# Reworked start-up, pool layout and background pacing of the fused selective-scan and FFN kernel

A Trainium2 kernel in Tile, reviewed for correctness before it was run.

## The reference

~~~python
import numpy as np
import jax
import jax.numpy as jnp
def _softmax(x, axis=-1):
    return jax.nn.softmax(x, axis=axis)
def _gelu(x):
    return jax.nn.gelu(x, approximate=True)
def _silu(x):
    return jax.nn.silu(x)
def _sigmoid(x):
    return jax.nn.sigmoid(x)
def _layernorm(x, axis=-1, eps=1e-05):
    m = jnp.mean(x, axis=axis, keepdims=True)
    v = jnp.var(x, axis=axis, keepdims=True)
    return (x - m) / jnp.sqrt(v + eps)
def _scatter_add(tgt, idx, src, axis=0):
    return tgt.at[idx].add(src)
def _segment_sum(src, seg, n):
    return jax.ops.segment_sum(src, seg, n)
kernel_name = 'mk_seq_postln_d1_jaxref_r4_f91004'
def setup_inputs(seed: int=0):
    np.random.seed(seed)
    _w = jnp.asarray
    def _L0_attn_setup():
        import jax, jax.numpy as jnp
        import numpy as np
        B_SZ, L, D, N, R = (2, 512, 512, 128, 128)
        key = jax.random.key(seed)
        ks = jax.random.split(key, 8)
        s = lambda k, shape: jax.random.normal(k, shape, jnp.float32) * 0.02
        return {'x': jax.random.normal(ks[0], (B_SZ, L, D), jnp.float32), 'norm_w': jnp.ones((D,), jnp.float32), 'select_proj_w': s(ks[1], (D, D)), 'select_proj_b': jnp.zeros((D,), jnp.float32), 'select_gate': jnp.ones((D,), jnp.float32), 'x_proj_w': s(ks[2], (R + 2 * N, D)), 'dt_proj_w': s(ks[3], (D, R)), 'dt_proj_b': jnp.zeros((D,), jnp.float32), 'A_log': s(ks[4], (D, N)), 'D_param': jnp.ones((D,), jnp.float32), 'out_proj_w': s(ks[5], (D, D))}
    _L0_attn_in = _L0_attn_setup()
    def _L0_ffn_setup():
        import jax, jax.numpy as jnp
        import numpy as np
        DIM_IN = 512
        DIM_HIDDEN = 2048
        key = jax.random.key(seed)
        k_x, k_g, k_u, k_d = jax.random.split(key, 4)
        s_in = 1.0 / np.sqrt(DIM_IN)
        s_hid = 1.0 / np.sqrt(DIM_HIDDEN)
        x = jax.random.normal(k_x, (4, 512, DIM_IN), dtype=jnp.float32)
        w_gate = jax.random.uniform(k_g, (DIM_HIDDEN, DIM_IN), jnp.float32, -s_in, s_in)
        w_up = jax.random.uniform(k_u, (DIM_HIDDEN, DIM_IN), jnp.float32, -s_in, s_in)
        w_down = jax.random.uniform(k_d, (DIM_IN, DIM_HIDDEN), jnp.float32, -s_hid, s_hid)
        return {'x': x, 'w_gate': w_gate, 'w_up': w_up, 'w_down': w_down}
    _L0_ffn_in = _L0_ffn_setup()
    _d = {'L0_attn_x': _L0_attn_in['x'], 'L0_attn_norm_w': _L0_attn_in['norm_w'], 'L0_attn_select_proj_w': _L0_attn_in['select_proj_w'], 'L0_attn_select_proj_b': _L0_attn_in['select_proj_b'], 'L0_attn_select_gate': _L0_attn_in['select_gate'], 'L0_attn_x_proj_w': _L0_attn_in['x_proj_w'], 'L0_attn_dt_proj_w': _L0_attn_in['dt_proj_w'], 'L0_attn_dt_proj_b': _L0_attn_in['dt_proj_b'], 'L0_attn_A_log': _L0_attn_in['A_log'], 'L0_attn_D_param': _L0_attn_in['D_param'], 'L0_attn_out_proj_w': _L0_attn_in['out_proj_w'], 'L0_ffn_w_gate': _L0_ffn_in['w_gate'], 'L0_ffn_w_up': _L0_ffn_in['w_up'], 'L0_ffn_w_down': _L0_ffn_in['w_down']}
    _x0 = _d['L0_attn_x']
    _d['L0_attn_x'] = jax.random.normal(jax.random.fold_in(jax.random.key(seed), 1), (2, 1024, 512), dtype=_x0.dtype)
    del _x0
    return _d
def reference(L0_attn_x, L0_attn_norm_w, L0_attn_select_proj_w, L0_attn_select_proj_b, L0_attn_select_gate, L0_attn_x_proj_w, L0_attn_dt_proj_w, L0_attn_dt_proj_b, L0_attn_A_log, L0_attn_D_param, L0_attn_out_proj_w, L0_ffn_w_gate, L0_ffn_w_up, L0_ffn_w_down):
    def _L0_attn_ref(x, norm_w, select_proj_w, select_proj_b, select_gate, x_proj_w, dt_proj_w, dt_proj_b, A_log, D_param, out_proj_w):
        import jax, jax.numpy as jnp
        import numpy as np
        B_SZ, L, D, N, R = (2, 512, 512, 128, 128)
        xn = x * jax.lax.rsqrt(jnp.mean(x * x, axis=-1, keepdims=True) + 1e-06) * norm_w
        mask = jax.nn.sigmoid((xn @ select_proj_w.T + select_proj_b) * select_gate)
        xn = xn * mask
        xp = xn @ x_proj_w.T
        delta = xp[..., :R]
        B_ssm = xp[..., R:R + N]
        C_ssm = xp[..., R + N:]
        delta = jax.nn.softplus(delta @ dt_proj_w.T + dt_proj_b)
        A = -jnp.exp(A_log)
        def step(h, inp):
            dt, bt, ct, xt = inp
            h = jnp.exp(dt[:, :, None] * A) * h + (dt * xt)[:, :, None] * bt[:, None, :]
            y = jnp.einsum('bdn,bn->bd', h, ct)
            return (h, y)
        h0 = jnp.zeros((x.shape[0], D, N), x.dtype)
        xs = (jnp.moveaxis(delta, 1, 0), jnp.moveaxis(B_ssm, 1, 0), jnp.moveaxis(C_ssm, 1, 0), jnp.moveaxis(xn, 1, 0))
        _, ys = jax.lax.scan(step, h0, xs)
        y = jnp.moveaxis(ys, 0, 1)
        return (y + x * D_param) @ out_proj_w.T
    def _L0_ffn_ref(x, w_gate, w_up, w_down):
        import jax, jax.numpy as jnp
        import numpy as np
        DIM_IN = 512
        DIM_HIDDEN = 2048
        gate = jnp.einsum('bsd,hd->bsh', x, w_gate)
        up = jnp.einsum('bsd,hd->bsh', x, w_up)
        gated = jax.nn.silu(gate) * up
        return jnp.einsum('bsh,dh->bsd', gated, w_down)
    x = L0_attn_x
    x = _layernorm(x + _L0_attn_ref(x, L0_attn_norm_w, L0_attn_select_proj_w, L0_attn_select_proj_b, L0_attn_select_gate, L0_attn_x_proj_w, L0_attn_dt_proj_w, L0_attn_dt_proj_b, L0_attn_A_log, L0_attn_D_param, L0_attn_out_proj_w), axis=-1)
    x = _layernorm(x + _L0_ffn_ref(x, L0_ffn_w_gate, L0_ffn_w_up, L0_ffn_w_down), axis=-1)
    return x
_drawn_inputs = setup_inputs
def setup_inputs(seed=0):
    import zlib
    import numpy as np
    out = dict(_drawn_inputs(seed))
    spreads = {'L0_attn_norm_w': (1.0, 0.2),
     'L0_attn_select_proj_b': (0.0, 0.8),
     'L0_attn_select_gate': (1.0, 0.6),
     'L0_attn_dt_proj_b': (0.0, 0.8),
     'L0_attn_D_param': (1.0, 0.2)}
    factors = {'L0_attn_dt_proj_w': 8.0, 'L0_attn_A_log': 38.692}
    for name, (base, spread) in spreads.items():
        noise = np.random.default_rng([zlib.crc32(name.encode()), seed]).standard_normal(out[name].shape)
        drawn = base * np.exp(spread * noise) if base else spread * noise
        out[name] = jnp.asarray(drawn.astype(out[name].dtype))
    for name, factor in factors.items():
        out[name] = (out[name] * factor).astype(out[name].dtype)
    return out
~~~

## The kernel before

This version passed the check below.

~~~python
from contextlib import ExitStack
import concourse.bass as bass
import concourse.tile as tile
from concourse import mybir
from concourse.bass import ts
from concourse.masks import make_identity
from concourse._compat import with_exitstack
FP = mybir.dt.float32
AF = mybir.ActivationFunctionType
ALU = mybir.AluOpType
PSUM = bass.MemoryType.PSUM
DRAM = bass.MemoryType.DRAM
P = 128
S = 32
TC = 256
ROUNDS = ((), (0, 1, 2), (), (), (3, 4, 5), (), (), (6, 7))
PARTS = (4, 0, 3, 3, 0, 3, 3, 0)
RMS_EPS = 1e-6
LN_EPS = 1e-5
V_NORM, V_SELB, V_GATE, V_DTB = range(4)
@with_exitstack
def kernel_body(
    ctx: ExitStack,
    tc: tile.TileContext,
    x: bass.AP,
    x_q: bass.AP,
    x_t: bass.AP,
    vecs: bass.AP,
    d_q: bass.AP,
    a_log: bass.AP,
    a_log_t: bass.AP,
    sel_t: bass.AP,
    xp_t: bass.AP,
    dtw_t: bass.AP,
    out_q: bass.AP,
    wgu_s: bass.AP,
    wd_s: bass.AP,
    out: bass.AP,
):
    nc = tc.nc
    ctx.enter_context(tc.manual_schedule())
    nc.scalar.preload_act_table_set("natural_log_exp_and_others")
    B, L, D = out.shape
    NTT = B * L // P
    N = a_log.shape[2]
    R = dtw_t.shape[0]
    NF = wgu_s.shape[0]
    NM = D // P
    NH = NF // 2
    NJ = TC // P
    HD = D // 2
    NSB = L // S
    NS = B * NSB
    SPC = TC // S
    NC = B * L // TC
    assert N == P and R == P and NM == 4
    xf = x.flatten_outer_dims().rearrange("(c p) d -> c p d", p=P)
    of = out.flatten_outer_dims().rearrange("(c p) d -> c p d", p=P)
    const = ctx.enter_context(tc.tile_pool(name="const", bufs=1))
    small = ctx.enter_context(tc.tile_pool(name="small", bufs=2))
    dram = ctx.enter_context(tc.tile_pool(name="dram", bufs=1, space=DRAM))
    dt0_d = dram.tile([NS, D], FP, name="dt0_d")
    u_d = dram.tile([B * L, D], FP, name="u_d")
    b_d = dram.tile([B * L, N], FP, name="b_d")
    ident = const.tile([P, P], FP, name="ident")
    make_identity(nc, ident)
    ones = const.tile([P, P], FP, name="ones")
    nc.gpsimd.memset(ones, 1.0)
    eps_r = const.tile([P, 1], FP, name="eps_r")
    nc.gpsimd.memset(eps_r, RMS_EPS)
    eps_l = const.tile([P, 1], FP, name="eps_l")
    nc.gpsimd.memset(eps_l, LN_EPS)
    hot = const.tile([P, S], FP, name="hot")
    nc.gpsimd.tensor_copy(hot, ident[:, 0:S])
    for g in range(1, 4):
        nc.gpsimd.tensor_tensor(hot, hot, ident[:, ts(g, S)], ALU.add)
    pick = const.tile([P, 4], FP, name="pick")
    nc.gpsimd.tensor_copy(pick, hot[:, 0:4])
    for g in range(1, 8):
        nc.gpsimd.tensor_tensor(pick, pick, hot[:, ts(g, 4)], ALU.add)
    main = tc.alloc_tile_pool(name="main", bufs=1)
    vec = main.tile([P, 4, NM], FP, name="vec")
    gate_b = main.tile([P, NM], FP, name="gate_b")
    neg = main.tile([P, 2, NM], FP, name="neg")
    a_t = main.tile([P, NM, N], FP, name="a_t")
    a_n = main.tile([P, D], FP, name="a_n")
    dq = main.tile([P, NM], FP, name="dq")
    out_w = main.tile([P, NM, D], FP, name="out_w")
    sel_w = main.tile([P, NM, D], FP, name="sel_w")
    xp_w = main.tile([P, NM, R + 2 * N], FP, name="xp_w")
    dt_w = main.tile([P, D], FP, name="dt_w")
    a_sb = main.tile([P, 3, 32, S], FP, name="a_sb")
    cz = [main.tile([P, 288], FP, name=f"cz{i}") for i in range(3)]
    pre_pool = tc.alloc_tile_pool(name="pre", bufs=1)
    step_pool = tc.alloc_tile_pool(name="step", bufs=2)
    half_pool = tc.alloc_tile_pool(name="half", bufs=2)
    post_pool = tc.alloc_tile_pool(name="post", bufs=1)
    ffn_pool = tc.alloc_tile_pool(name="ffn", bufs=1)
    ps_y = tc.alloc_tile_pool(name="ps_y", bufs=1, space=PSUM)
    ps_m = tc.alloc_tile_pool(name="ps_m", bufs=1, space=PSUM)
    ps_bu = tc.alloc_tile_pool(name="ps_bu", bufs=2, space=PSUM)
    ps_a = tc.alloc_tile_pool(name="ps_a", bufs=2, space=PSUM)
    x_tr = x_t.rearrange("(k p) t -> p k t", p=P)
    first_xT = pre_pool.tile([P, NM, TC], FP, tag="xT", name="xT_0")
    nc.sync.dma_start(first_xT, x_tr[:, :, 0:TC])
    nc.sync.dma_start(vec, vecs)
    nc.sync.dma_start(sel_w, sel_t.rearrange("(k p) e -> p k e", p=P))
    nc.sync.dma_start(xp_w, xp_t.rearrange("(k p) e -> p k e", p=P))
    nc.sync.dma_start(dt_w, dtw_t)
    nc.sync.dma_start(a_t, a_log)
    nc.sync.dma_start(a_n, a_log_t)
    nc.sync.dma_start(dq, d_q)
    nc.sync.dma_start(out_w, out_q.rearrange("(k p) e -> p k e", p=P))
    nc.gpsimd.memset(a_sb, 0.0)
    for t in cz:
        nc.gpsimd.memset(t, 0.0)
    def col(group, m):
        return vec[:, group, m : m + 1]
    for t in (a_t, a_n):
        nc.scalar.activation(t, t, AF.Exp)
        nc.gpsimd.tensor_scalar_mul(t, t, -1.0)
    nc.gpsimd.tensor_tensor(gate_b, vec[:, V_SELB, :], vec[:, V_GATE, :], ALU.mult)
    nc.gpsimd.tensor_scalar_mul(neg[:, 0, :], vec[:, V_GATE, :], -1.0)
    nc.gpsimd.tensor_scalar_mul(neg[:, 1, :], gate_b, -1.0)
    made = {}
    bank_pool = [ps_m]
    def misc(name):
        return bank_pool[0].tile([P, 512], FP, tag="m", name=name)
    def pre(c):
        if c == 0:
            xT = first_xT
        else:
            xT = pre_pool.tile([P, NM, TC], FP, tag="xT", name=f"xT_{c}")
            nc.sync.dma_start(xT, x_tr[:, :, ts(c, TC)])
        rms = pre_pool.tile([P, TC], FP, tag="rms", name=f"rms_{c}")
        low = pre_pool.tile([P, TC], FP, tag="low", name=f"low_{c}")
        dt = pre_pool.tile([P, NM, TC], FP, tag="dt", name=f"dt_{c}", bufs=2)
        u = pre_pool.tile([P, NM, TC], FP, tag="u", name=f"u_{c}")
        c_sb = pre_pool.tile([P, TC], FP, tag="c_sb", name=f"c_sb_{c}", bufs=2)
        made[c] = dt, c_sb
        xn = xT
        def matmuls(ps, w, m, rhs):
            for k in range(NM):
                nc.tensor.matmul(
                    ps[:, 0:TC], w[:, k, ts(m, P)], rhs[:, k, :],
                    start=(k == 0), stop=(k == NM - 1),
                )
                yield "H" if k + 1 < NM else "E"
        yield "E"
        yield "E"
        yield "E"
        nc.scalar.activation(u, xT, AF.Square)
        yield "P"
        ps = misc(f"ss_{c}")
        for k in range(NM):
            nc.tensor.matmul(
                ps[:, 0:TC], ones, u[:, k, :], start=(k == 0), stop=(k == NM - 1)
            )
            yield "H" if k + 1 < NM else "E"
        nc.scalar.activation(rms, ps[:, 0:TC], AF.Ln, bias=eps_r, scale=1.0 / D)
        nc.scalar.activation(rms, rms, AF.Exp, scale=-0.5)
        yield "E"
        for m in range(NM):
            nc.scalar.activation(xT[:, m, :], xT[:, m, :], AF.Copy, scale=col(V_NORM, m))
        yield "E"
        nc.gpsimd.tensor_tensor(
            xn, xT, rms.unsqueeze(1).to_broadcast([P, NM, TC]), ALU.mult
        )
        yield "E"
        yield "P"
        for m in range(NM):
            ps = misc(f"sel_{c}_{m}")
            yield from matmuls(ps, sel_w, m, xn)
            nc.scalar.activation(
                u[:, m, :], ps[:, 0:TC], AF.Relu,
                bias=neg[:, 1, m : m + 1], scale=neg[:, 0, m : m + 1],
            )
            nc.scalar.activation(
                dt[:, m, :], ps[:, 0:TC], AF.Abs, bias=gate_b[:, m : m + 1], scale=col(V_GATE, m)
            )
            yield "P" if m + 1 < NM else "E"
        yield from softplus(dt, u)
        nc.scalar.activation(dt, dt, AF.Exp, scale=-1.0)
        yield "E"
        nc.gpsimd.tensor_tensor(xn, xn, dt, ALU.mult)
        yield "E"
        yield "P"
        for g, dst in ((0, low), (2, c_sb)):
            ps = misc(f"xp_{c}_{g}")
            yield from matmuls(ps, xp_w, g, xn)
            nc.scalar.copy(dst, ps[:, 0:TC])
            yield "P"
        ps = misc(f"b_{c}")
        for j in range(NJ):
            for k in range(NM):
                nc.tensor.matmul(
                    ps[:, ts(j, N)], xn[:, k, ts(j, P)], xp_w[:, k, R : R + N],
                    start=(k == 0), stop=(k == NM - 1),
                )
            yield "H" if j + 1 < NJ else "E"
        bt = pre_pool.tile([P, NJ, N], FP, tag="bt", name=f"bt_{c}")
        nc.scalar.copy(bt, ps[:, 0:TC].rearrange("p (j n) -> p j n", j=NJ))
        nc.sync.dma_start(b_d[ts(c, TC), :].rearrange("(j p) n -> p j n", p=P), bt)
        yield "P"
        for a in range(0, NM, 2):
            ps = misc(f"z_{c}_{a}")
            for m in (a, a + 1):
                nc.tensor.matmul(
                    ps[:, ts(m - a, TC)], dt_w[:, ts(m, P)], low, start=True, stop=True
                )
                yield "H" if m == a else "E"
            for m in (a, a + 1):
                z = ps[:, ts(m - a, TC)]
                nc.scalar.activation(u[:, m, :], z, AF.Relu, bias=col(V_DTB, m))
                nc.scalar.activation(dt[:, m, :], z, AF.Abs, bias=col(V_DTB, m))
            yield "P" if a == 0 else "E"
        yield from softplus(dt, u)
        nc.gpsimd.tensor_tensor(u, dt, xn, ALU.mult)
        yield "E"
        for j in range(NJ):
            yield "P"
            ps = misc(f"uT_{c}_{j}")
            for m in range(NM):
                nc.tensor.transpose(ps[:, ts(m, P)], u[:, m, ts(j, P)], ident)
                if m == 1:
                    yield "H"
            yield "E"
            t = pre_pool.tile([P, D], FP, tag="row", name=f"uT_{c}_{j}")
            nc.scalar.copy(t, ps)
            nc.sync.dma_start(u_d[c * TC + j * P : c * TC + (j + 1) * P, :], t)
        yield "P"
        ps = misc(f"t0_{c}")
        for m in range(NM):
            nc.tensor.matmul(
                ps[0:SPC, ts(m, P)],
                dt[:, m, :].rearrange("p (s t) -> p s t", t=S)[:, :, 0], ident,
                start=True, stop=True,
            )
        yield "E"
        t = pre_pool.tile([P, D], FP, tag="row", name=f"t0_{c}")
        nc.scalar.copy(t[0:SPC, :], ps[0:SPC, :])
        nc.sync.dma_start(dt0_d[ts(c, SPC), :], t[0:SPC, :])
    def softplus(a, r):
        nc.scalar.activation(a, a, AF.Exp, scale=-1.0)
        yield "E"
        nc.scalar.activation(a, a, AF.Ln, bias=ones[:, 0:1])
        yield "E"
        nc.gpsimd.tensor_tensor(a, a, r, ALU.add)
        yield "E"
    def toks(st):
        return ts(st % SPC, S)
    prepared, carried, dus, ddts, hs, ys = {}, {}, {}, {}, {}, {}
    def load(st):
        ub = step_pool.tile([P, 2, P], FP, tag="ub", name=f"ub_{st}")
        rows = u_d[ts(st, S), :].rearrange("t (m g c) -> g t m c", g=4, c=32)
        for g in range(4):
            nc.sync.dma_start(
                ub[ts(g, S), 0, :].rearrange("t (m c) -> t m c", c=32), rows[g]
            )
            nc.sync.dma_start(ub[ts(g, S), 1, :], b_d[ts(st, S), :])
        prepared[st] = ub
        nc.gpsimd.tensor_copy(
            cz[st % 3][:, 28:284].rearrange("p (b w) -> p b w", w=32)[:, :, 0:4],
            made[st // SPC][1][:, toks(st)].rearrange("p (b t) -> p b t", t=4),
        )
        cd = step_pool.tile([P, D], FP, tag="cd", name=f"cd_{st}")
        nc.sync.dma_start(cd, dt0_d[st : st + 1, :].to_broadcast([P, D]))
        carried[st] = cd
    def carry_a(st):
        cd = carried[st]
        nc.gpsimd.tensor_tensor(cd, a_n, cd, ALU.mult)
        nc.scalar.activation(cd, cd, AF.Exp)
    def carry_h(st, i):
        if st % NSB == 0:
            return
        cd = carried[st].rearrange("p (b i e) -> p b i e", i=2, e=16)[:, :, i, :]
        last = hs[2 * (st - 1) + i][:, :, S - 1].rearrange("p (b e) -> p b e", e=16)
        nc.gpsimd.tensor_tensor(cd, cd, last, ALU.mult)
    def diag(j, part):
        h, a = j // 2, 2 * (j % 2)
        if h >= 2 * NS:
            return
        st, i = divmod(h, 2)
        name, m = divmod(part, 2)
        shape = [P, 2, 16, S]
        if name == 0:
            if m == 0:
                ddts[j] = half_pool.tile(shape, FP, tag="ddt", name=f"ddt_{j}")
            nc.gpsimd.tensor_tensor(
                ddts[j][:, m, :, :],
                made[st // SPC][0][:, a + m, toks(st)].unsqueeze(1).to_broadcast([P, 16, S]),
                hot[:, ts(i, 16)].unsqueeze(2).to_broadcast([P, 16, S]),
                ALU.mult,
            )
        else:
            if m == 0:
                dus[j] = half_pool.tile(shape, FP, tag="du", name=f"du_{j}")
            uv = prepared[st][:, 0, :].rearrange("p (m i e) -> p m i e", i=2, e=16)[:, :, i, :]
            nc.gpsimd.tensor_tensor(
                dus[j][:, m, :, :],
                uv[:, a + m, :].unsqueeze(2).to_broadcast([P, 16, S]),
                hot.unsqueeze(1).to_broadcast([P, 16, S]),
                ALU.mult,
            )
    NG = NS * 16
    def place(k):
        h, r = divmod(k, 8)
        m, pair = divmod(r, 2)
        return h, m, pair
    def decay_mm(k, b):
        h, m, pair = place(k)
        g = 2 * pair + b
        ps = ps_a.tile([P, 16, S], FP, tag="a", name=f"a_{k}_{b}")
        nc.tensor.matmul(
            ps, a_t[ts(g, 32), m, :], ddts[k // 4][ts(g, 32), m % 2, :, :],
            start=True, stop=True,
        )
        return ps
    def decay_exp(k, b, ps):
        nc.scalar.activation(
            a_sb[:, k % 3, ts(b, 16), 1:], ps[:, :, 1:], AF.Exp
        )
    def y_round(h, b):
        st, i = divmod(h, 2)
        if i == 0 and b == 0:
            ys[st] = ps_y.tile([P, 512], FP, tag="y", name=f"y_{st}")
        at = 28 + 28 * b
        for m in range(NM):
            nc.tensor.matmul(
                ys[st][ts(m, 32), ts(i, 256)], cz[st % 3][:, at : at + 32],
                hs[h][:, ts(m, 64), ts(b, 4)],
                start=(i == 0 and b == 0), stop=(i == 1 and b == 7),
                skip_group_check=True,
            )
    def y_out(st):
        tt, s = divmod(st, 4)
        if s == 0:
            yrs[tt] = post_pool.tile([P, 4, P], FP, tag="yr", name=f"yr_{tt}")
        yc = post_pool.tile([P, P, 4], FP, tag="yc", name=f"yc_{st}")
        nc.scalar.copy(yc, ys.pop(st).rearrange("p (q t) -> p q t", t=4))
        nc.gpsimd.tensor_tensor(yc, yc, pick.unsqueeze(1).to_broadcast([P, P, 4]), ALU.mult)
        nc.gpsimd.tensor_tensor(yc[:, :, 0:2], yc[:, :, 0:2], yc[:, :, 2:4], ALU.add)
        nc.gpsimd.tensor_tensor(yrs[tt][:, s, :], yc[:, :, 0], yc[:, :, 1], ALU.add)
        if s == 3:
            work.add(post(tt), front=True)
    yrs = {}
    def post(tt):
        zT = post_pool.tile([P, NM, P], FP, tag="zT", name=f"zT_{tt}")
        nc.sync.dma_start(zT, x_q.rearrange("(m p) t -> p m t", p=P)[:, :, ts(tt, P)])
        yield "E"
        yield "E"
        nc.gpsimd.tensor_tensor(zT, zT, dq.unsqueeze(2).to_broadcast([P, NM, P]), ALU.mult)
        yield "E"
        yield "P"
        ps = misc(f"zT_{tt}")
        for s in range(4):
            nc.tensor.transpose(ps[:, ts(s, P)], yrs[tt][:, s, :], ident)
            if s == 1:
                yield "H"
        yield "E"
        z = zT.rearrange("p m (s t) -> p s m t", t=S)
        nc.vector.tensor_tensor(
            z, z, ps.rearrange("p (s m t) -> p s m t", m=NM, t=S), ALU.add
        )
        x1 = post_pool.tile([P, D], FP, tag="x1", name=f"x1_{tt}", bufs=4)
        nc.sync.dma_start(x1, xf[tt])
        yield "P"
        ps = misc(f"op_{tt}")
        for half in (slice(0, 256), slice(256, 512)):
            for k in range(NM):
                nc.tensor.matmul(
                    ps[:, half], zT[:, k, :], out_w[:, k, half], start=(k == 0), stop=(k == NM - 1)
                )
                yield "H" if half.start == 0 or k + 1 < NM else "E"
        nc.vector.tensor_tensor(x1, x1, ps, ALU.add)
        yield "E"
        yield from normalize(x1, f"a{tt}")
        x1s.append(x1)
        if tt % NJ == NJ - 1:
            work.add(ffn(tt // NJ))
    def normalize(t, name):
        mv = stats_of(t, name)
        yield "E"
        rstd = deviation_of(mv, name)
        yield "E"
        nc.gpsimd.tensor_scalar(t, t, mv[:, 0:1], rstd, ALU.subtract, ALU.mult)
    x1s = []
    def ffn(c):
        rows = x1s[NJ * c : NJ * c + NJ]
        pieces = []
        def fetch(n):
            while len(pieces) < min(n, 2 * (NH + 4)):
                part, i = divmod(len(pieces), NH + 4)
                t = ffn_pool.tile([P, 2 * D], FP, tag="w", name=f"w_{c}_{part}_{i}", bufs=4)
                if i < NH:
                    nc.sync.dma_start(t, wgu_s[part * NH + i])
                else:
                    nc.sync.dma_start(t, wd_s[part, i - NH])
                pieces.append(t)
        fetch(2)
        x1T = ffn_pool.tile([P, NM, TC], FP, tag="x1T", name=f"x1T_{c}")
        for j in range(NJ):
            yield "P"
            ps = misc(f"x1T_{c}_{j}")
            for m in range(NM):
                nc.tensor.transpose(ps[:, ts(m, P)], rows[j][:, ts(m, P)], ident)
                if m == 1:
                    yield "H"
            yield "E"
            nc.scalar.copy(x1T[:, :, ts(j, P)], ps.rearrange("p (m t) -> p m t", t=P))
        for part in range(2):
            hid = ffn_pool.tile([P, NH, TC], FP, tag="hid", name=f"hid_{c}_{part}")
            ready = []
            for f in range(NH):
                at = part * (NH + 4) + f
                fetch(at + 3)
                w = pieces[at].rearrange("p (a k h) -> p a k h", a=2, k=NM)
                yield "P"
                ps = misc(f"gu_{c}_{part}_{f}")
                for a in range(2):
                    for k in range(NM):
                        nc.tensor.matmul(
                            ps[:, ts(a, TC)], w[:, a, k, :], x1T[:, k, :],
                            start=(k == 0), stop=(k == NM - 1),
                        )
                        yield "E" if a and k + 1 == NM else "H"
                gu = ffn_pool.tile([P, 2, TC], FP, tag="gu", name=f"gu_{c}_{part}_{f}", bufs=2)
                nc.scalar.copy(gu, ps.rearrange("p (a t) -> p a t", a=2))
                work.add(silu(gu, hid[:, f, :], f"{c}_{part}_{f}", ready), front=True)
            while len(ready) < NH:
                yield "E"
            for half in range(2):
                at = part * (NH + 4) + NH + 2 * half
                fetch(at + 2)
                for j in range(NJ):
                    yield "P"
                    ps = misc(f"d_{c}_{part}_{half}_{j}")
                    for f in range(NH):
                        w = pieces[at + f // 4].rearrange("p (f d) -> p f d", f=4)
                        nc.tensor.matmul(
                            ps[:, 0:HD], hid[:, f, ts(j, P)], w[:, f % 4, :],
                            start=(f == 0), stop=(f == NH - 1),
                        )
                        yield "H" if f + 1 < NH else "E"
                    row = rows[j][:, ts(half, HD)]
                    nc.vector.tensor_tensor(row, row, ps[:, 0:HD], ALU.add)
                    if part and half:
                        work.add(last(NJ * c + j, rows[j]))
                fetch(at + 4)
    def silu(gu, dst, name, ready):
        e = ffn_pool.tile([P, TC], FP, tag="e", name=f"e_{name}", bufs=2)
        g = gu[:, 0, :]
        nc.gpsimd.tensor_scalar_max(g, g, -80.0)
        nc.gpsimd.tensor_tensor(gu[:, 1, :], g, gu[:, 1, :], ALU.mult)
        yield "E"
        nc.scalar.activation(e, g, AF.Exp, scale=-1.0)
        nc.scalar.activation(e, e, AF.Ln, bias=ones[:, 0:1])
        nc.scalar.activation(e, e, AF.Exp, scale=-1.0)
        nc.gpsimd.tensor_tensor(dst, gu[:, 1, :], e, ALU.mult)
        ready.append(dst)
    def last(tt, row):
        yield "E"
        yield from normalize(row, f"f{tt}")
        nc.sync.dma_start(of[tt], row)
    def stats_of(t, name):
        stats = small.tile([P, 6], FP, tag="stats", name=f"stats_{name}")
        mv = small.tile([P, 2], FP, tag="mv", name=f"mv_{name}")
        nc.vector.bn_stats(stats, t)
        nc.vector.bn_aggr(mv, stats)
        return mv
    def deviation_of(mv, name):
        rstd = small.tile([P, 1], FP, tag="rstd", name=f"rstd_{name}")
        nc.scalar.activation(rstd, mv[:, 1:2], AF.Ln, bias=eps_l)
        nc.scalar.activation(rstd, rstd, AF.Exp, scale=-0.5)
        return rstd
    class Work:
        def __init__(self):
            self.gens, self.holder = [], None
        def add(self, gen, front=False):
            item = [gen, next(gen)]
            self.gens.insert(0, item) if front else self.gens.append(item)
            return item
        def step(self, item):
            kind = next(item[0], None)
            if kind is None:
                self.gens.remove(item)
            item[1] = kind
        def others(self):
            for item in list(self.gens):
                if item[1] == "E":
                    if self.holder is item:
                        self.holder = None
                    self.step(item)
        def tensor(self):
            if self.holder is not None:
                if self.holder[1] != "H":
                    return False
                self.step(self.holder)
                return True
            for item in self.gens:
                if item[1] == "P":
                    self.holder = item
                    self.step(item)
                    return True
            return False
        def finish(self, item):
            while item in self.gens:
                self.others()
                self.tensor()
    work = Work()
    def run(gen):
        for _ in gen:
            pass
    run(pre(0))
    load(0)
    carry_a(0)
    for part in range(4):
        diag(0, part)
    diag(1, 0)
    for b in range(2):
        decay_exp(0, b, decay_mm(0, b))
    pres, credit = {}, 0
    for k in range(NG):
        h, m, pair = place(k)
        st, i = divmod(h, 2)
        r = k % 8
        work.others()
        if r == 0:
            hs[h] = half_pool.tile([P, 256, S], FP, tag="h", name=f"h_{h}")
            if i == 1 and st:
                y_out(st - 1)
            if i == 0:
                if st % SPC == 0 and st // SPC + 1 < NC:
                    pres[st // SPC + 1] = work.add(pre(st // SPC + 1), front=True)
                if st + 1 < NS:
                    if (st + 1) % SPC == 0:
                        work.finish(pres[(st + 1) // SPC])
                    load(st + 1)
        bu = ps_bu.tile([P, 32, S], FP, tag="bu", name=f"bu_{k}")
        nxt = []
        for b in range(2):
            g = 2 * pair + b
            nc.tensor.matmul(
                bu[:, ts(b, 16), :], prepared[st][ts(g, 32), 1, :],
                dus[k // 4][ts(g, 32), m % 2, :, :],
                start=True, stop=True,
            )
            if k + 1 < NG:
                nxt.append(decay_mm(k + 1, b))
        if nxt:
            decay_exp(k + 1, 0, nxt[0])
        if st % NSB:
            left = carried[st].rearrange("p (b i e) -> p b i e", i=2, e=16)
            first = bu[:, :, 0].rearrange("p (b e) -> p b e", e=16)
            at = 4 * m + 2 * pair
            nc.vector.tensor_tensor(first, first, left[:, at : at + 2, i, :], ALU.add)
        if nxt:
            decay_exp(k + 1, 1, nxt[1])
        nc.vector.tensor_tensor_scan(
            hs[h][:, ts(r, 32), :].rearrange("p q t -> p (q t)"),
            a_sb[:, k % 3, :, :].rearrange("p q t -> p (q t)"),
            bu.rearrange("p q t -> p (q t)"),
            0.0, ALU.mult, ALU.add,
        )
        if h:
            for b in ROUNDS[r]:
                y_round(h - 1, b)
        credit = min(credit + PARTS[r], 6)
        while PARTS[r] and credit > 0 and work.tensor():
            credit -= 1
        j, r4 = divmod(k, 4)
        if r4 == 3:
            diag(j + 2, 0)
        else:
            diag(j + 1, r4 + 1)
        if r == 1:
            if i == 0 and st:
                carry_h(st, 1)
            if i == 1 and st + 1 < NS:
                carry_h(st + 1, 0)
        if r == 5 and i == 0 and st + 1 < NS:
            carry_a(st + 1)
    for j in range(8):
        y_round(2 * NS - 1, j)
    y_out(NS - 1)
    ps_a.release()
    ps_bu.release()
    bank_pool[0] = tc.alloc_tile_pool(name="ps_m2", bufs=6, space=PSUM)
    while work.gens:
        work.others()
        work.tensor()
    for pool in (
        bank_pool[0], ps_m, ps_y, ffn_pool, post_pool, half_pool, step_pool, pre_pool, main
    ):
        pool.release()
def _laid_out(i):
    import numpy as np
    a = {k: np.asarray(v) for k, v in i.items()}
    d, n = a["L0_attn_A_log"].shape
    x = a["L0_attn_x"]
    def columns(v):
        return v.reshape(d // P, P).T
    q = np.arange(d).reshape(d // P, 4, 2, 16).transpose(0, 2, 1, 3).reshape(-1)
    gu = np.stack([a["L0_ffn_w_gate"], a["L0_ffn_w_up"]])
    gu = gu.reshape(2, -1, P, d // P, P).transpose(1, 4, 0, 3, 2).reshape(-1, P, 2 * d)
    wd = a["L0_ffn_w_down"].T.reshape(2, 2, 4, P, 2, d // 2)
    wd = wd.transpose(0, 4, 1, 3, 2, 5).reshape(2, 4, P, 2 * d)
    vecs = np.stack(
        [
            columns(a["L0_attn_norm_w"]),
            columns(a["L0_attn_select_proj_b"]),
            columns(a["L0_attn_select_gate"]),
            columns(a["L0_attn_dt_proj_b"]),
        ],
        axis=1,
    )
    return {
        "x": x,
        "x_q": x.reshape(-1, d).T[q],
        "x_t": x.reshape(-1, d).T,
        "vecs": vecs,
        "d_q": columns(a["L0_attn_D_param"][q]),
        "a_log": a["L0_attn_A_log"].reshape(d // P, P, n).transpose(1, 0, 2),
        "a_log_t": a["L0_attn_A_log"].T,
        "sel_t": a["L0_attn_select_proj_w"].T,
        "xp_t": a["L0_attn_x_proj_w"].T,
        "dtw_t": a["L0_attn_dt_proj_w"].T,
        "out_q": a["L0_attn_out_proj_w"].T[q],
        "wgu_s": gu,
        "wd_s": wd,
    }
def kernel(**inputs):
    import numpy as _np
    import concourse.bacc as _bacc
    import concourse.tile as _tile
    from concourse import mybir as _mybir
    from concourse.bass_utils import run_bass_kernel_spmd as _run
    nc = _bacc.Bacc("TRN2", target_bir_lowering=False, num_devices=1)
    arrays, args = {}, []
    for name, a in _laid_out(inputs).items():
        a = _np.ascontiguousarray(a)
        arrays[f"in_{name}_dram"] = a
        args.append(nc.dram_tensor(f"in_{name}_dram", a.shape, _mybir.dt.from_np(a.dtype), kind="ExternalInput").ap())
    shape = arrays["in_x_dram"].shape
    args.append(nc.dram_tensor("out_0_dram", shape, _mybir.dt.float32, kind="ExternalOutput").ap())
    with _tile.TileContext(nc) as tc:
        kernel_body(tc, *args)
    r = _run(nc, [arrays], core_ids=[0])
    return r.results[0]["out_0_dram"]
~~~

## The change

The change shortens the head and tail of the kernel and smooths the background work between scan steps. The first chunk's preparation borrows six PSUM banks, splits its GpSimd passes in halves and starts the first load early; the negation of the decay matrix moves into the `scale=-1.0` of the exponentials. FFN blocks now run strictly one after another and stream weight pieces from one ordered list, and layer-norm's last step moves to ScalarE. After the scan, the scan pools are freed for a double-buffered `hid`, so both gate/up halves can precede the down projection.

~~~diff
--- before.py
+++ after.py
@@ -90,17 +90,17 @@
     xp_w = main.tile([P, NM, R + 2 * N], FP, name="xp_w")
     dt_w = main.tile([P, D], FP, name="dt_w")
     a_sb = main.tile([P, 3, 32, S], FP, name="a_sb")
     cz = [main.tile([P, 288], FP, name=f"cz{i}") for i in range(3)]
+    post_pool = tc.alloc_tile_pool(name="post", bufs=1)
+    ffn_pool = tc.alloc_tile_pool(name="ffn", bufs=1)
     pre_pool = tc.alloc_tile_pool(name="pre", bufs=1)
     step_pool = tc.alloc_tile_pool(name="step", bufs=2)
     half_pool = tc.alloc_tile_pool(name="half", bufs=2)
-    post_pool = tc.alloc_tile_pool(name="post", bufs=1)
-    ffn_pool = tc.alloc_tile_pool(name="ffn", bufs=1)
     ps_y = tc.alloc_tile_pool(name="ps_y", bufs=1, space=PSUM)
     ps_m = tc.alloc_tile_pool(name="ps_m", bufs=1, space=PSUM)
-    ps_bu = tc.alloc_tile_pool(name="ps_bu", bufs=2, space=PSUM)
-    ps_a = tc.alloc_tile_pool(name="ps_a", bufs=2, space=PSUM)
+    bank_pool = [tc.alloc_tile_pool(name="ps_m0", bufs=6, space=PSUM)]
+    hid_pool = [ffn_pool]
     x_tr = x_t.rearrange("(k p) t -> p k t", p=P)
     first_xT = pre_pool.tile([P, NM, TC], FP, tag="xT", name="xT_0")
     nc.sync.dma_start(first_xT, x_tr[:, :, 0:TC])
     nc.sync.dma_start(vec, vecs)
@@ -115,16 +115,15 @@
     for t in cz:
         nc.gpsimd.memset(t, 0.0)
     def col(group, m):
         return vec[:, group, m : m + 1]
-    for t in (a_t, a_n):
-        nc.scalar.activation(t, t, AF.Exp)
-        nc.gpsimd.tensor_scalar_mul(t, t, -1.0)
     nc.gpsimd.tensor_tensor(gate_b, vec[:, V_SELB, :], vec[:, V_GATE, :], ALU.mult)
     nc.gpsimd.tensor_scalar_mul(neg[:, 0, :], vec[:, V_GATE, :], -1.0)
     nc.gpsimd.tensor_scalar_mul(neg[:, 1, :], gate_b, -1.0)
+    def decay():
+        for t in (a_t, a_n):
+            nc.scalar.activation(t, t, AF.Exp)
     made = {}
-    bank_pool = [ps_m]
     def misc(name):
         return bank_pool[0].tile([P, 512], FP, tag="m", name=name)
     def pre(c):
         if c == 0:
@@ -162,12 +161,15 @@
         yield "E"
         for m in range(NM):
             nc.scalar.activation(xT[:, m, :], xT[:, m, :], AF.Copy, scale=col(V_NORM, m))
         yield "E"
-        nc.gpsimd.tensor_tensor(
-            xn, xT, rms.unsqueeze(1).to_broadcast([P, NM, TC]), ALU.mult
-        )
-        yield "E"
+        if c == 0:
+            decay()
+        for a in (slice(0, 2), slice(2, 4)):
+            nc.gpsimd.tensor_tensor(
+                xn[:, a, :], xT[:, a, :], rms.unsqueeze(1).to_broadcast([P, 2, TC]), ALU.mult
+            )
+            yield "E"
         yield "P"
         for m in range(NM):
             ps = misc(f"sel_{c}_{m}")
             yield from matmuls(ps, sel_w, m, xn)
@@ -181,10 +183,11 @@
             yield "P" if m + 1 < NM else "E"
         yield from softplus(dt, u)
         nc.scalar.activation(dt, dt, AF.Exp, scale=-1.0)
         yield "E"
-        nc.gpsimd.tensor_tensor(xn, xn, dt, ALU.mult)
-        yield "E"
+        for a in (slice(0, 2), slice(2, 4)):
+            nc.gpsimd.tensor_tensor(xn[:, a, :], xn[:, a, :], dt[:, a, :], ALU.mult)
+            yield "E"
         yield "P"
         for g, dst in ((0, low), (2, c_sb)):
             ps = misc(f"xp_{c}_{g}")
             yield from matmuls(ps, xp_w, g, xn)
@@ -214,10 +217,11 @@
                 nc.scalar.activation(u[:, m, :], z, AF.Relu, bias=col(V_DTB, m))
                 nc.scalar.activation(dt[:, m, :], z, AF.Abs, bias=col(V_DTB, m))
             yield "P" if a == 0 else "E"
         yield from softplus(dt, u)
-        nc.gpsimd.tensor_tensor(u, dt, xn, ALU.mult)
-        yield "E"
+        for a in (slice(0, 2), slice(2, 4)):
+            nc.gpsimd.tensor_tensor(u[:, a, :], dt[:, a, :], xn[:, a, :], ALU.mult)
+            yield "E"
         for j in range(NJ):
             yield "P"
             ps = misc(f"uT_{c}_{j}")
             for m in range(NM):
@@ -227,8 +231,12 @@
             yield "E"
             t = pre_pool.tile([P, D], FP, tag="row", name=f"uT_{c}_{j}")
             nc.scalar.copy(t, ps)
             nc.sync.dma_start(u_d[c * TC + j * P : c * TC + (j + 1) * P, :], t)
+            if c == 0 and j == 0:
+                load(0)
+                diag(0, 0)
+                diag(0, 1)
         yield "P"
         ps = misc(f"t0_{c}")
         for m in range(NM):
             nc.tensor.matmul(
@@ -244,10 +252,11 @@
         nc.scalar.activation(a, a, AF.Exp, scale=-1.0)
         yield "E"
         nc.scalar.activation(a, a, AF.Ln, bias=ones[:, 0:1])
         yield "E"
-        nc.gpsimd.tensor_tensor(a, a, r, ALU.add)
-        yield "E"
+        for m in (slice(0, 2), slice(2, 4)):
+            nc.gpsimd.tensor_tensor(a[:, m, :], a[:, m, :], r[:, m, :], ALU.add)
+            yield "E"
     def toks(st):
         return ts(st % SPC, S)
     prepared, carried, dus, ddts, hs, ys = {}, {}, {}, {}, {}, {}
     def load(st):
@@ -262,15 +271,18 @@
         nc.gpsimd.tensor_copy(
             cz[st % 3][:, 28:284].rearrange("p (b w) -> p b w", w=32)[:, :, 0:4],
             made[st // SPC][1][:, toks(st)].rearrange("p (b t) -> p b t", t=4),
         )
-        cd = step_pool.tile([P, D], FP, tag="cd", name=f"cd_{st}")
-        nc.sync.dma_start(cd, dt0_d[st : st + 1, :].to_broadcast([P, D]))
-        carried[st] = cd
+        if st % NSB:
+            cd = step_pool.tile([P, D], FP, tag="cd", name=f"cd_{st}")
+            nc.sync.dma_start(cd, dt0_d[st : st + 1, :].to_broadcast([P, D]))
+            carried[st] = cd
     def carry_a(st):
+        if st % NSB == 0:
+            return
         cd = carried[st]
         nc.gpsimd.tensor_tensor(cd, a_n, cd, ALU.mult)
-        nc.scalar.activation(cd, cd, AF.Exp)
+        nc.scalar.activation(cd, cd, AF.Exp, scale=-1.0)
     def carry_h(st, i):
         if st % NSB == 0:
             return
         cd = carried[st].rearrange("p (b i e) -> p b i e", i=2, e=16)[:, :, i, :]
@@ -317,9 +329,9 @@
         )
         return ps
     def decay_exp(k, b, ps):
         nc.scalar.activation(
-            a_sb[:, k % 3, ts(b, 16), 1:], ps[:, :, 1:], AF.Exp
+            a_sb[:, k % 3, ts(b, 16), 1:], ps[:, :, 1:], AF.Exp, scale=-1.0
         )
     def y_round(h, b):
         st, i = divmod(h, 2)
         if i == 0 and b == 0:
@@ -381,24 +393,34 @@
     def normalize(t, name):
         mv = stats_of(t, name)
         yield "E"
         rstd = deviation_of(mv, name)
-        yield "E"
-        nc.gpsimd.tensor_scalar(t, t, mv[:, 0:1], rstd, ALU.subtract, ALU.mult)
-    x1s = []
+        off = small.tile([P, 1], FP, tag="off", name=f"off_{name}")
+        yield "E"
+        nc.gpsimd.tensor_scalar(off, mv[:, 0:1], rstd, -1.0, ALU.mult, ALU.mult)
+        nc.scalar.activation(t, t, AF.Identity, bias=off, scale=rstd)
+    x1s, finished = [], [0]
     def ffn(c):
         rows = x1s[NJ * c : NJ * c + NJ]
+        order = ["g0", "g1", "d0", "d1"] if hid_pool[0] is not ffn_pool else ["g0", "d0", "g1", "d1"]
+        sources = []
+        for what in order:
+            part = int(what[1])
+            if what[0] == "g":
+                sources += [wgu_s[part * NH + i] for i in range(NH)]
+            else:
+                sources += [wd_s[part, i] for i in range(4)]
         pieces = []
         def fetch(n):
-            while len(pieces) < min(n, 2 * (NH + 4)):
-                part, i = divmod(len(pieces), NH + 4)
-                t = ffn_pool.tile([P, 2 * D], FP, tag="w", name=f"w_{c}_{part}_{i}", bufs=4)
-                if i < NH:
-                    nc.sync.dma_start(t, wgu_s[part * NH + i])
-                else:
-                    nc.sync.dma_start(t, wd_s[part, i - NH])
-                pieces.append(t)
-        fetch(2)
+            while len(pieces) < min(n, len(sources)):
+                i = len(pieces)
+                pieces.append(
+                    ffn_pool.tile([P, 2 * D], FP, tag="w", name=f"w_{c}_{i}", bufs=4)
+                )
+                nc.sync.dma_start(pieces[i], sources[i])
+        while finished[-1] < c:
+            yield "E"
+        fetch(3)
         x1T = ffn_pool.tile([P, NM, TC], FP, tag="x1T", name=f"x1T_{c}")
         for j in range(NJ):
             yield "P"
             ps = misc(f"x1T_{c}_{j}")
@@ -407,32 +429,36 @@
                 if m == 1:
                     yield "H"
             yield "E"
             nc.scalar.copy(x1T[:, :, ts(j, P)], ps.rearrange("p (m t) -> p m t", t=P))
-        for part in range(2):
-            hid = ffn_pool.tile([P, NH, TC], FP, tag="hid", name=f"hid_{c}_{part}")
-            ready = []
-            for f in range(NH):
-                at = part * (NH + 4) + f
-                fetch(at + 3)
-                w = pieces[at].rearrange("p (a k h) -> p a k h", a=2, k=NM)
-                yield "P"
-                ps = misc(f"gu_{c}_{part}_{f}")
-                for a in range(2):
-                    for k in range(NM):
-                        nc.tensor.matmul(
-                            ps[:, ts(a, TC)], w[:, a, k, :], x1T[:, k, :],
-                            start=(k == 0), stop=(k == NM - 1),
-                        )
-                        yield "E" if a and k + 1 == NM else "H"
-                gu = ffn_pool.tile([P, 2, TC], FP, tag="gu", name=f"gu_{c}_{part}_{f}", bufs=2)
-                nc.scalar.copy(gu, ps.rearrange("p (a t) -> p a t", a=2))
-                work.add(silu(gu, hid[:, f, :], f"{c}_{part}_{f}", ready), front=True)
+        hids, at = {}, 0
+        for what in order:
+            part = int(what[1])
+            if what[0] == "g":
+                hid = hid_pool[0].tile([P, NH, TC], FP, tag="hid", name=f"hid_{c}_{part}")
+                hids[part] = hid, []
+                for f in range(NH):
+                    fetch(at + 3)
+                    w = pieces[at].rearrange("p (a k h) -> p a k h", a=2, k=NM)
+                    at += 1
+                    yield "P"
+                    ps = misc(f"gu_{c}_{part}_{f}")
+                    for a in range(2):
+                        for k in range(NM):
+                            nc.tensor.matmul(
+                                ps[:, ts(a, TC)], w[:, a, k, :], x1T[:, k, :],
+                                start=(k == 0), stop=(k == NM - 1),
+                            )
+                            yield "E" if a and k + 1 == NM else "H"
+                    gu = ffn_pool.tile([P, 2, TC], FP, tag="gu", name=f"gu_{c}_{part}_{f}", bufs=2)
+                    nc.scalar.copy(gu, ps.rearrange("p (a t) -> p a t", a=2))
+                    work.add(silu(gu, hid[:, f, :], f"{c}_{part}_{f}", hids[part][1]), front=True)
+                continue
+            hid, ready = hids[part]
             while len(ready) < NH:
                 yield "E"
             for half in range(2):
-                at = part * (NH + 4) + NH + 2 * half
-                fetch(at + 2)
+                fetch(at + 4)
                 for j in range(NJ):
                     yield "P"
                     ps = misc(f"d_{c}_{part}_{half}_{j}")
                     for f in range(NH):
@@ -444,18 +470,20 @@
                         yield "H" if f + 1 < NH else "E"
                     row = rows[j][:, ts(half, HD)]
                     nc.vector.tensor_tensor(row, row, ps[:, 0:HD], ALU.add)
                     if part and half:
-                        work.add(last(NJ * c + j, rows[j]))
-                fetch(at + 4)
+                        work.add(last(NJ * c + j, rows[j]), front=True)
+                at += 2
+        finished.append(c + 1)
     def silu(gu, dst, name, ready):
         e = ffn_pool.tile([P, TC], FP, tag="e", name=f"e_{name}", bufs=2)
         g = gu[:, 0, :]
         nc.gpsimd.tensor_scalar_max(g, g, -80.0)
         nc.gpsimd.tensor_tensor(gu[:, 1, :], g, gu[:, 1, :], ALU.mult)
         yield "E"
         nc.scalar.activation(e, g, AF.Exp, scale=-1.0)
         nc.scalar.activation(e, e, AF.Ln, bias=ones[:, 0:1])
+        yield "E"
         nc.scalar.activation(e, e, AF.Exp, scale=-1.0)
         nc.gpsimd.tensor_tensor(dst, gu[:, 1, :], e, ALU.mult)
         ready.append(dst)
     def last(tt, row):
@@ -511,13 +539,15 @@
     def run(gen):
         for _ in gen:
             pass
     run(pre(0))
-    load(0)
-    carry_a(0)
-    for part in range(4):
-        diag(0, part)
+    diag(0, 2)
+    diag(0, 3)
     diag(1, 0)
+    bank_pool.pop().release()
+    bank_pool.append(ps_m)
+    ps_bu = tc.alloc_tile_pool(name="ps_bu", bufs=2, space=PSUM)
+    ps_a = tc.alloc_tile_pool(name="ps_a", bufs=2, space=PSUM)
     for b in range(2):
         decay_exp(0, b, decay_mm(0, b))
     pres, credit = {}, 0
     for k in range(NG):
@@ -565,9 +595,11 @@
         if h:
             for b in ROUNDS[r]:
                 y_round(h - 1, b)
         credit = min(credit + PARTS[r], 6)
-        while PARTS[r] and credit > 0 and work.tensor():
+        for _ in range(min(credit, 4) if PARTS[r] else 0):
+            if not work.tensor():
+                break
             credit -= 1
         j, r4 = divmod(k, 4)
         if r4 == 3:
             diag(j + 2, 0)
@@ -585,14 +617,15 @@
     y_out(NS - 1)
     ps_a.release()
     ps_bu.release()
     bank_pool[0] = tc.alloc_tile_pool(name="ps_m2", bufs=6, space=PSUM)
+    for pool in (half_pool, step_pool, pre_pool):
+        pool.release()
+    hid_pool[0] = tc.alloc_tile_pool(name="hid", bufs=2)
     while work.gens:
         work.others()
         work.tensor()
-    for pool in (
-        bank_pool[0], ps_m, ps_y, ffn_pool, post_pool, half_pool, step_pool, pre_pool, main
-    ):
+    for pool in (bank_pool[0], ps_m, ps_y, hid_pool[0], ffn_pool, post_pool, main):
         pool.release()
 def _laid_out(i):
     import numpy as np
     a = {k: np.asarray(v) for k, v in i.items()}
~~~

## The check

The check is the build for the chip, then a run in the instruction-level simulator with its race detector on. The run must end, and the outputs must be finite and agree with the reference within bounds. The ways it can end:

A. it passes
B. a data race: two accesses to the same memory (SBUF, PSUM or DRAM) that nothing orders, a PSUM bank conflict among them
C. a semaphore race: a wait that different increments can meet, or an increment or clear that is not ordered with a wait and can change what the wait sees
D. deadlock or hang: instructions wait on each other for ever, whether the build finds the cycle, the simulator stops, or the run times out
E. NaN or inf turns up in an output or on the way
F. wrong values: finite, but they differ from the reference by more than the check allows
G. a read of memory that was never written or still holds another tile's data, or an access out of bounds
H. the build refuses the kernel: no space, an operand or instruction that the hardware rules do not allow, or a check of the builder such as low-precision accumulation
I. the chip stops the program with an error

## The review, before the run

**Tile slots against trace order (most at risk).** The schedule is manual, so it is safe if a tile's first write comes after the last access of the tile whose slot it takes; traced earlier, it holds up everything behind it on its engine and can deadlock.

- `x1`, `bufs=4`: the DMA of `x1_{2c+4}` in `post` takes the slot of `x1_{2c}`, whose last access is in `last(2c)`, the first of the two `last` generators of `ffn(c)`.
  - Demand per 128-trip chunk is 39 (`pre`) + 20 (two `post`) + 196 (`ffn`) = 255 tensor steps. `PARTS` grants 256, less what the cap of 6 drops.
  - Tracing credit trip by trip, with the new `yield "E"` in `silu` and the limit of 4, `ffn(0)` to `ffn(4)` end near trips 12, 30, 41, 44 and 49 of chunk c+2.
  - The deadline is about trip 76. `ffn(5)` has no `pre` beside its end. This holds with over 20 trips to spare.
- Overlapping FFNs: `while finished[-1] < c: yield "E"` keeps `x1T`, `hid` and `w` to one FFN. `ffn(0)` passes at once because `finished = [0]`.
- `w`, 4 slots:
  - In a gate phase `fetch(at + 3)` reaches piece `at+2`, over the slot of `at-2`, whose matmuls are traced.
  - In a down phase `fetch(at + 4)` reaches `at+3`, over `at-1`, also done.
  - Both orders give 24 sources, and `at` walks 8+4+8+4 or 8+8+4+4 consistently.
- `gu` and `e`, 2 slots: `silu(f)` ends two passes after its copy. Eight matmul steps at no more than 4 a trip need two passes per `gu`, so `gu_{f+2}` comes at least four passes later.
- `mv`, `rstd`, `off`, 2 slots: a normalize lives three passes and successive ones are at least two passes apart, so at most two are live.
- `yr`, one slot: the transposes of `post` are traced within about 6 trips after it is added; the next `yr` write is 16 trips after.
- `pre` ends near trip 50 of its chunk, so `work.finish` at trip 112 has nothing left to run.

**PSUM banks.** Start: `ps_y` 1 + `ps_m` 1 + `ps_m0` 6 = 8. Loop: 1 + 1 + `ps_bu` 2×2 + `ps_a` 2 = 8. Tail: 1 + 1 + 6 = 8. A tile held across the switch keeps its own reference into `ps_m`, which stays allocated.

**SBUF.** Roughly 202 KiB per partition against about 208 usable; `off` adds only bytes. `hid` takes 16 KiB from freed space.

**Pool release.** `half_pool`, `step_pool` and `pre_pool` go after `y_round(2 * NS - 1, j)` and `y_out(NS - 1)`. Remaining generators read no tile of these three pools. The SBUF releases are in stack order among themselves, but `ps_y`, `ps_m` and `ps_m2` were allocated later and are still live. That is legal if the stack is kept per memory space. This deserves the least trust.

**Early load.** `load(0)` follows the write of `u_d` rows 0–127 and needs rows 0–31; `b_d`, `c_sb` and the final `dt` are already written. `diag(0, 0)` and `diag(0, 1)` read only `dt` and `hot`. `diag(0, 2)` comes after `prepared[0]` exists. Tile orders the DRAM tiles.

**Skipped carries.** `carried[0]` and `carried[32]` no longer exist. Every reader is guarded: `if st % NSB:`, and the early returns in `carry_a` and `carry_h`.

**Numerics.** `a_t` and `a_n` are now positive. Both consumers, `decay_exp` and `carry_a`, carry `scale=-1.0`, so exp(-A·dt) is unchanged. `decay()` runs once, under `c == 0`, before any consumer. `off` = -mean·rstd gives `rstd*t + off`, the same layer norm. Identity takes bias and scale pointers and, by the Trainium skill's page "ScalarE: Activation LUTs", sits in every table set as filler.

**Halved operations.** `slice(0, 2)` and `slice(2, 4)` cover all four blocks at each site, and every consumer follows the second half.

**Tail.** `ffn(7)` starts after `hid_pool[0]` is replaced, so it takes the `g0 g1 d0 d1` order with two slots. Earlier FFNs keep `g0 d0 g1 d1`, safe with either pool.

Chances: A 87%, B 2%, C 1%, D 4%, E 0.5%, F 1.5%, G 1%, H 2.5%, I 0.5%.
Forecast: A.

## The result

The version passed the check. It also gave the right result on a Trainium2 chip.

## An earlier try

An earlier version of this change deadlocked:

~~~text
DeadlockException: Deadlock detected!
Tile w_3_2_11921 (needed by I-11922, InstDMACopy from kernel.py::419) is waiting for a slot of tag 'w' of pool 'ffn' (bufs=4); all of that tag's slots are held by w_2_22_11545, w_2_23_11547, w_3_0_11917, w_3_1_11919.
Tile d_2_1_1_1_12341 (needed by I-12342, InstMatmult from kernel.py::464) is waiting for a slot of tag 'm' of pool 'ps_m' (bufs=1); all of that tag's slots are held by z_5_2_12319.
If the tiles on a line above must be live at the same time, raise bufs= for their tag or give some of them another tag.
  line 676, in kernel: with _tile.TileContext(nc) as tc:
~~~

From that version to this one:

~~~diff
--- before.py
+++ after.py
@@ -398,7 +398,7 @@
         yield "E"
         nc.gpsimd.tensor_scalar(off, mv[:, 0:1], rstd, -1.0, ALU.mult, ALU.mult)
         nc.scalar.activation(t, t, AF.Identity, bias=off, scale=rstd)
-    x1s = []
+    x1s, finished = [], [0]
     def ffn(c):
         rows = x1s[NJ * c : NJ * c + NJ]
         order = ["g0", "g1", "d0", "d1"] if hid_pool[0] is not ffn_pool else ["g0", "d0", "g1", "d1"]
@@ -417,6 +417,8 @@
                     ffn_pool.tile([P, 2 * D], FP, tag="w", name=f"w_{c}_{i}", bufs=4)
                 )
                 nc.sync.dma_start(pieces[i], sources[i])
+        while finished[-1] < c:
+            yield "E"
         fetch(3)
         x1T = ffn_pool.tile([P, NM, TC], FP, tag="x1T", name=f"x1T_{c}")
         for j in range(NJ):
@@ -471,6 +473,7 @@
                     if part and half:
                         work.add(last(NJ * c + j, rows[j]), front=True)
                 at += 2
+        finished.append(c + 1)
     def silu(gu, dst, name, ready):
         e = ffn_pool.tile([P, TC], FP, tag="e", name=f"e_{name}", bufs=2)
         g = gu[:, 0, :]
~~~

## Why

**The gate between FFN blocks.** This place is settled by comparison. The earlier try differs only by the lines with `finished`, and it deadlocked.

- There `fetch(3)` ran as soon as `work.add(ffn(tt // NJ))` called `next(gen)`, because nothing yielded before it.
- In code order the DMA into `w_3_2` (I-11922) comes first. The four slots of tag `w` then hold `w_2_22`, `w_2_23`, `w_3_0` and `w_3_1`.
- The first two are the last down pieces of `ffn(2)`. They are still needed by `d_2_1_1_1`, whose matmul is I-12342, later in code order. So an earlier instruction waits for a slot that only a later one can free.
- That matmul waits in turn for the one bank of `ps_m`, held by `z_5_2`. The readers of `z_5_2` are traced before `d_2_1_1_1`, because `Work` clears `holder` only when it runs the step that emits them.
- What keeps those readers from running is not printed. An inference: the stuck DMA sits in the `nc.sync` stream, and loads traced behind it, such as `cd`, feed ScalarE work ahead of those readers.

Now `while finished[-1] < c` yields "E" until `finished.append(c + 1)`, which stands after the last down matmul of the previous block. By then pieces 20 to 23 have been read, so `fetch(3)` takes slots whose last readers are already traced. The same gate keeps the single `x1T` and `hid` slots to one block. The kernel before had no gate, called `fetch(2)` here and passed; two new pieces beside the last two fill exactly four slots. Using `fetch(2)` in the new code without the gate is not run.

**Pieces inside one block.** In a gate phase `fetch(at + 3)` reaches `at+2` and reuses the slot of `at-2`. In a down phase `fetch(at + 4)` reaches `at+3` and reuses `at-1`. Both older pieces are finished in code order. One piece more in the down phase would take the slot of a piece the current half still reads (not run).

**`hid`.** The order `g0 g1 d0 d1` needs two live `hid` tiles. It is chosen only if `hid_pool[0] is not ffn_pool`, that is, after the pool with `bufs=2` exists. Taking that order on the single slot of `ffn_pool` would make the second `hid` wait for down matmuls traced later (not run).

**The early `load(0)`.** It now runs inside `pre(0)`, before the store to `dt0_d`. It is safe because the `cd` load stands under `if st % NSB:`. Without that guard the load would read a row of `dt0_d` before anything wrote it (not run). `u_d` rows 0 to 127, `b_d` rows 0 to 255, `c_sb` and the final `dt` of chunk 0 are already written at that point, and `load(0)` needs only rows 0 to 31 of `u_d` and `b_d`.

**Sign of the decay.** `a_t` and `a_n` stay positive, and both consumers, `decay_exp` and `carry_a`, carry `scale=-1.0`. Missing one would turn decay into growth (not run).

**Memory.** PSUM counts 1 + 1 + 6 banks at the start, 1 + 1 + 4 + 2 in the loop, and 1 + 1 + 6 in the tail. Moving `post` and `ffn` ahead of `pre`, `step` and `half` lets the last three be released first, in stack order. The build accepted it.

**Not settled.** The four `x1` slots depend on pacing: 255 tensor steps of demand per 128 trips against 256 granted at most. The pass shows that this pacing works at this size; it does not show how much is to spare. The earlier try stopped in the build, so it says nothing about values.

## On a chip

A simulator pass alone does not prove the result on silicon, and this kernel chains ScalarE's table-based `Exp` and `Ln` throughout. For this version the chip run also gave the right result, which closes the question for that run only.

## The review in hindsight

The forecast was right. The deciding step was "`while finished[-1] < c: yield "E"` keeps `x1T`, `hid` and `w` to one FFN", together with the piece arithmetic for `fetch(at + 3)` and `fetch(at + 4)`. The earlier try confirms it: without those lines the build deadlocks on tag `w`.

Two things were left unsaid. The review rightly headed tile slots "most at risk", and the place that failed in the earlier try, the hand-over of `w` slots between blocks, lies there. It listed the gate as safe without working out what happens without it.

Under "Skipped carries" it checked that every reader of `carried` is guarded. It did not say that the guard in `load` itself is now required, since `load(0)` comes before the store to `dt0_d`.

The trip numbers for the ends of the FFN blocks remain an estimate; the pass agrees with them but does not measure them.

## What to carry to other kernels

When a generator prefetches into a rotating tag, count the slots across two successive generators, not only within one. If the new one's first fetch runs before the old one's last reader is traced, as with `fetch(3)` on four slots, the build can deadlock. Check also what runs at the moment a generator is added, because an `add` that calls `next(gen)`, as `Work.add` does, emits everything before its first yield there. A flag set after the last reader and polled before the first fetch cured it here.
